# A change to a kernel

A Trainium2 kernel in raw Bass. Each change is traced through the code before it is run; then its result is given, and at the end why.

## The inputs

From the reference program:

~~~python
kernel_name = 'mk_sandwich_d2_jaxref_r8_1a3faf'
~~~

The reference program's inputs, by name, type and shape:

~~~text
L0_attn_x: float32 [1, 2048, 128]
L0_attn_WQ: float32 [128, 128]
L0_attn_WK: float32 [128, 128]
L0_attn_WV: float32 [128, 128]
L0_attn_WO: float32 [128, 128]
L0_ffn_fast_b: float32 [16, 16]
L0_ffn_w_fc: float32 [512, 128]
L0_ffn_w_proj: float32 [128, 512]
L0_ffn_u: float32 [512, 16]
L0_ffn_v: float32 [16, 128]
L0_ffn_gate: float32 []
L1_attn_W_in: float32 [512, 128]
L1_attn_conv_w: float32 [256, 1, 4]
L1_attn_conv_b: float32 [256]
L1_attn_W_x: float32 [96, 256]
L1_attn_W_dt: float32 [256, 64]
L1_attn_b_dt: float32 [256]
L1_attn_A_log: float32 [256, 16]
L1_attn_D_param: float32 [256]
L1_attn_W_out: float32 [128, 256]
L1_ffn_W: float32 [128, 128]
L1_ffn_b: float32 [128]
L1_ffn_lora_down: float32 [4, 100]
L1_ffn_lora_up: float32 [50, 4]
L1_ffn_down_aux: float32 [100, 128]
L1_ffn_up_aux: float32 [128, 50]
~~~

## The kernel

This version passes the check below. Parts that the changes do not touch are left out, as marked.

~~~python
from contextlib import ExitStack
import numpy as np
import concourse.bass as bass
from concourse import mybir
ALU = mybir.AluOpType
ACT = mybir.ActivationFunctionType
AX = mybir.AxisListType
F32 = mybir.dt.float32
BF16 = mybir.dt.bfloat16
I32 = mybir.dt.int32
P = 128
S = 2048
D = 128
HEADS, DK = 16, 8
TILES = S // P
CW = 512
CHUNKS = S // CW
TPC = CW // P
# ... lines 19 to 23 left out
HALVES = DI // P
# ... lines 25 to 29 left out
SPLIT_Q = (0, 0, 1, 1, 0, 2)
SPLIT_K = (0, 1, 0, 1, 2, 0)
ROWS = ROUND * DK
HALF = 64
NORMS = 8
# ... lines 35 to 37 left out
PAIRS = GROUPS // 2
SUBS = 32 // CPG
def build(nc, a):
    ctx = ExitStack()
    with ctx:
        def sb(name, shape, dt=F32):
            return ctx.enter_context(nc.sbuf_tensor(name, shape, dt))
        def sem(name):
            return ctx.enter_context(nc.semaphore(name))
        banks = ctx.enter_context(nc.psum_tensor("bank", [P, 8, CW], F32))
        bank = [banks[:, i, :] for i in range(8)]
# ... lines 49 to 53 left out
        xn = sb("xn", [P, 2, TPC, D])
        xT = sb("xT", [P, 4 + S])
        xTc = [xT[:, 4 + CW * c:4 + CW * (c + 1)] for c in range(CHUNKS)]
        stats = sb("stats", [P, 2 * TILES, 6])
        moments = sb("moments", [P, NORMS * TILES, 2])
        lnvar = sb("lnvar", [P, NORMS * TILES])
        rstd = sb("rstd", [P, NORMS * TILES])
        nrm = sb("nrm", [P, 2, TPC, D])
# ... lines 62 to 79 left out
        sub = xT[:, 4:].rearrange("p (i e) -> p i e", e=D)
        xc = arena_q[:, 0:4096].rearrange("p (h t) -> p h t", h=2)
        sz = arena_q[:, 4096:8192].rearrange("p (h t) -> p h t", h=2)
# ... lines 83 to 85 left out
        NB, NH, NHC = 2, 2, 4
        bu_ring = [ring[:, i:i + 2, :] for i in (0, 2)]
        h_ring = [ring[:, i:i + 2, :] for i in (4, 6)]
        hc_ring = [ring[:, i:i + 2, :] for i in (8, 10, 12, 14)]
# ... lines 90 to 97 left out
        ident = sb("ident", [P, P])
# ... lines 99 to 101 left out
        squares = sb("squares", [P, 3 * TILES])
        ones = sb("ones", [P, P])
# ... lines 104 to 107 left out
        gather = sb("gather", [P, SUBS, 32])
# ... lines 109 to 113 left out
        w_v = sb("w_v", [RANK, D])
# ... lines 115 to 125 left out
        w_l = probs[:, 1, 0, 0:D]
        b_l = sb("b_l", [1, D])
        l_down = sb("l_down", [LR, DDIM])
        l_up = sb("l_up", [UDIM, LR])
        d_aux = probs[0:DDIM, 1, 0, D:2 * D]
        u_aux = probs[:, 1, 0, 2 * D:2 * D + UDIM]
        tern_fc = attn[:, 0, :, :]
        tern_pj = attn[:, 1, :, :].rearrange("p i e -> p (i e)")
        tmp_w = nrm[:, :, :, :].rearrange("p a i e -> p a (i e)")
        scl = sb("scl", [P, 3, HT + 1])
        fcT = sb("fcT", [P, HIDDEN])
        pjT = sb("pjT", [P, HT, D])
        uT = probs[0:RANK, 1, 1, :]
        fbT = probs[0:RANK, 1, 2, 0:RANK]
        q1 = probs[0:RANK, 1, 2, D:2 * D]
# ... lines 141 to 145 left out
        woutT = sb("woutT", [P, HALVES, D])
# ... lines 147 to 151 left out
        uaT = probs[0:UDIM, 1, 2, 2 * D:3 * D]
        r1 = probs[0:LR, 1, 2, 3 * D:4 * D]
        r2 = probs[0:UDIM, 1, 3, 0:D]
        wlT = sb("wlT", [P, D])
# ... lines 156 to 158 left out
        y_a, y_b = probs[:, 0, 0:2, :], probs[:, 0, 2, :]
# ... lines 160 to 164 left out
        eps_col = sb("eps_col", [P, 1])
        h_last, h_next = sb("h_last", [P, 1]), sb("h_next", [P, 1])
        two_ones = float(np.array([0x3F803F80], np.uint32).view(np.float32)[0])
        def q_bank(c, m):
            return bank[(1 if c % 2 == 0 else 4) + m]
        def prep_bank(n):
            return bank[6 + n % 2]
        dxc_ps = banks[:, 0:2, :]
        y_ps = bank[6]
# ... lines 174 to 179 stand in the diff
            c, r = divmod(m, GROUPS)
            hf, r = divmod(r, GROUPS // HALVES)
            return c, hf, r % 4, r // 4
        bc_rows = nc.dram_tensor("bc_rows", (2 * NST, S), F32, kind="Internal").ap()
        scratch = nc.dram_tensor("split_parts", (2, 3, P, S), BF16, kind="Internal").ap()
        x_in = [sem(f"x_in{c}") for c in range(CHUNKS)]
        wqkv_in, weights_in = sem("wqkv_in"), sem("weights_in")
        N_WEIGHTS = 22
        PREP_SLOTS = 11
        consts = sem("consts")
        stats_of = [sem(f"stats{k}") for k in range(8)]
        moments_of = [sem(f"moments{k}") for k in range(8)]
        lnvar_of = [sem(f"lnvar{k}") for k in range(8)]
        rstd_of = [sem(f"rstd{k}") for k in range(8)]
        dve_step = sem("dve_step")
        act_step = sem("act_step")
        xn_done = [sem(f"xn_done{k}") for k in range(4)]
        xT_ps = [sem(f"xT_ps{k}") for k in range(4)]
        xT_done = [sem(f"xT_done{k}") for k in range(4)]
# ... lines 199 to 210 left out
        x1_done, x2_done, x3_done, x4_done = (sem(f"x{i}_done") for i in range(1, 5))
        fc_ps, relu_done, relu2_done, pj_ps = sem("fc_ps"), sem("relu_done"), sem("relu2_done"), sem("pj_ps")
        pre_ps, silu_done = sem("pre_ps"), sem("silu_done")
        dtl_ps, dtl_done, bc_kept = sem("dtl_ps"), sem("dtl_done"), sem("bc_kept")
        bc_in = [sem(f"bc_in{c}") for c in range(CHUNKS)]
        dt_ps, sp_a_done, sp_exp, sp_ln, delta_done, dxc_done = (sem(n) for n in ("dt_ps", "sp_a_done", "sp_exp", "sp_ln", "delta_done", "dxc_done"))
        bt_ps, diag_done, bm_ps, bnd_b_done, bnd_abs, bnd_exp, bnd_done = (sem(n) for n in ("bt_ps", "diag_done", "bm_ps", "bnd_b_done", "bnd_abs", "bnd_exp", "bnd_done"))
        over_done, over_ps, flag_done = sem("over_done"), sem("over_ps"), sem("flag_done")
        delta_ps, dxc_in, decay_done, bu_done, h_done, hc_done, hc_used = (
# ... lines 220 to 226 stand in the diff
        squared = {k: sem(f"squared{k}") for k in (5, 6, 7)}
        nrm_done, x_uncentred = sem("nrm_done"), sem("x_uncentred")
        unit = [(u // QUADS, u % QUADS) for u in range(UNITS)]
        pieces = [[(i, m, g) for g in range(c + 1) for i in range(TPC) for m in range(2)] for c, _ in unit]
        steps = [TPC * (c + 1) for c, _ in unit]
        piece_base = [sum(len(p) for p in pieces[:u]) for u in range(UNITS + 1)]
        step_base = [sum(steps[:u]) for u in range(UNITS + 1)]
        FIRST = 2
# ... lines 235 to 241 left out
        def piece_keys(v, p):
            i, _, g = pieces[v][p]
            return CW if g < unit[v][0] else P * (i + 1)
        def deal_pieces():
# ... lines 246 to 250 left out
            for c, n in zip([c for c, _ in unit], steps):
# ... lines 252 to 254 left out
            at, done = [], 0
            for s in range(STEPS):
                rate = max([(work[n] - work[done]) / (room[t] - room[s]) for t, n in due.items() if t > s] + [0])
                upto = done
                while upto < len(order) and (work[upto + 1] + work[upto]) / 2 - work[done] < rate * (room[s + 1] - room[s]):
                    upto += 1
                upto = max([upto] + [n for t, n in due.items() if t == s + 1])
                at.append(order[done:upto])
                done = upto
# ... lines 264 to 298 left out
        Y_AT, YOUT_AT, SQUARE5, NORM5, ADD5, SQUARE6, NORM6 = 2, 4, 4, 5, 5, 7, 8
        XT3_AT, TAKE3_AT, FIN_AT, SQUARE7, NORM7, ADD7 = 9, 9, 10, 11, 12, 12
        SUM_LAG = 3
        Q = CHUNKS * PAIRS
        block = ctx.enter_context(nc.Block())
        @block.sync
        def _(sp):
            xr = a["L0_attn_x"][0].rearrange("(i p) e -> p i e", p=P)
            for c in range(CHUNKS):
                sp.dma_start(x[:, TPC * c:TPC * (c + 1), :], xr[:, TPC * c:TPC * (c + 1), :]).then_inc(x_in[c], 16)
                if c == 0:
                    for n, w in enumerate(("WQ", "WK", "WV", "WO")):
                        sp.dma_start(w_qkvo[:, n, :], a[f"L0_attn_{w}"]).then_inc(wqkv_in, 16)
            d = lambda dst, src, **k: sp.dma_start(dst, src, **k).then_inc(weights_in, 16)
# ... lines 313 to 322 left out
            d(gate[0:RANK, :], a["L0_ffn_gate"].to_broadcast([RANK, 1]))
# ... lines 324 to 329 left out
            d(b_l[0:1, :], a["L1_ffn_b"].rearrange("(a o) -> a o", a=1))
# ... lines 331 to 334 left out
            def stack_q(c):
                for par in range(2):
                    for t in range(ROUND):
                        src = scratch[0, SPLIT_Q[t]].rearrange("(hp par d) t -> par d hp t", par=2, d=DK)[par]
                        row = HALF * par + DK * t
                        sp.dma_start(qs[row:row + DK, c % 2, :, :], src[:, :, CW * c:CW * (c + 1)]).then_inc(stacked[c], 16)
            def stack_k(c):
                for par in range(2):
                    for t in range(ROUND):
                        src = scratch[1, SPLIT_K[t]].rearrange("(hp par d) t -> par d hp t", par=2, d=DK)[par]
                        row = HALF * par + DK * t
                        sp.dma_start(ks[row:row + DK, :, CW * c:CW * (c + 1)],
                                     src[:, :, CW * c:CW * (c + 1)]).then_inc(stacked[c], 16)
            def store_parts(c):
                for m in range(2):
                    sp.wait_ge(parts_done, 2 * c + m + 1)
                    sp.dma_start(scratch[m, :, :, CW * c:CW * (c + 1)].rearrange("s p t -> p s t"),
                                 parts[:, c % 2, m, :, :]).then_inc(parts_stored[c], 16)
            store_parts(0)
            sp.wait_ge(parts_stored[0], 32)
            sp.wait_ge(pads, 2)
# ... lines 356 to 358 left out
            sp.wait_ge(parts_stored[1], 32)
            stack_q(1)
            stack_k(1)
            for u, (c, quad) in enumerate(unit):
                if u in (4, 6):
                    store_parts(u // 2)
                    sp.wait_ge(parts_stored[u // 2], 32)
                    stack_k(u // 2)
                for c2 in range(2, CHUNKS):
                    if u in next(t for t in turn_at[step_base[QUADS * (c2 - 1)]:] if t)[:1]:
                        sp.wait_ge(sT_ps, 4 * step_base[QUADS * (c2 - 1)])
                        stack_q(c2)
                sp.wait_ge(maxT_done, u + 1)
                for n in range(4):
                    row = HALF * (n % 2) + ROWS
                    sp.dma_start(qs[row:row + 3, c % 2, 2 * quad + n // 2, :],
                                 maxT[3 * n:3 * n + 3, u % 2, :]).then_inc(max_rows[u % 2], 16)
            for c in range(CHUNKS):
                t = slice(CW * c, CW * (c + 1))
                sp.wait_ge(dtl_done, c + 1)
                sp.dma_start(bc_rows[:, t], dtl[DTR:96, c % 2, :]).then_inc(bc_kept, 16)
                sp.wait_ge(bc_kept, 16 * (c + 1))
                for k, dst in enumerate((b_rep, c_rep)):
# ... lines 382 to 391 stand in the diff
                ins.then_inc(consts, 1)
                pool.wait_ge(consts, n)
            chained(nc.gpsimd.memset(ident[:], 1.0), 1)
            chained(nc.gpsimd.affine_select(out=ident[:], in_=ident[:], compare_op=ALU.is_equal, fill=0.0, base=0,
                                            pattern=[[-1, P]], channel_multiplier=1), 2)
            nc.gpsimd.memset(ones[:], 1.0).then_inc(consts, 1)
            nc.gpsimd.memset(xT[:, 0:4], 0.0).then_inc(consts, 1)
            nc.gpsimd.tensor_copy(ident_b[:], ident[:]).then_inc(consts, 1)
            nc.gpsimd.tensor_scalar(centre[:], ident[:], 1.0 / D, None, ALU.subtract).then_inc(consts, 1)
# ... lines 401 to 424 left out
            chained(nc.gpsimd.memset(gather[:], 1.0), 21)
            chained(nc.gpsimd.affine_select(out=gather[:], in_=gather[:], compare_op=ALU.is_ge, fill=0.0, base=0,
                                            pattern=[[P, SUBS], [-NST, 32]], channel_multiplier=1), 22)
            chained(nc.gpsimd.affine_select(out=gather[:], in_=gather[:], compare_op=ALU.is_ge, fill=0.0, base=NST - 1,
                                            pattern=[[-P, SUBS], [NST, 32]], channel_multiplier=-1), 23)
            for u, (c, quad) in enumerate(unit):
                if c and quad == 0:
                    pool.wait_ge(xn_done[0], CHUNKS)
                    for c2 in ((0,), (1,), (2, 3))[c - 1]:
                        for i in range(TPC * c2, TPC * (c2 + 1)):
                            ins = nc.gpsimd.tensor_scalar(x[:, i, :], x[:, i, :], moments[:, i, 0:1], None, ALU.subtract)
                        ins.then_inc(x_centred, 1)
                for j in range(TPC * c, steps[u]):
                    s_ = step_base[u] + j
                    q0 = P * (j - TPC * c)
                    for m in range(2):
                        pool.wait_ge(exp_done, 4 * s_ + 2 * m + 2)
                        now = probs[:, s_ % 3, 2 * m:2 * m + 2, q0:q0 + P]
                        nc.gpsimd.affine_select(out=now, in_=now, compare_op=ALU.is_ge, fill=0.0, base=0,
                                                pattern=[[0, 2], [1, P]], channel_multiplier=-1).then_inc(masked, 1)
            for k in range(ROUNDS):
                if in_round(k, 0):
                    for m in range(HT):
# ... lines 448 to 450 left out
                        nc.gpsimd.tensor_tensor(relu2[:, k % 2, m, :], relu[:, m, :], relu[:, m, :],
                                                ALU.mult).then_inc(relu2_done, 1)
            def clip_input(q):
                b = bu_ring[q % NB]
                pool.wait_ge(bu_done, q + 1)
# ... lines 456 to 458 left out
            for hf in range(HALVES):
                nc.gpsimd.tensor_scalar(d_diag[:, hf, :], ident[:, :], d_par[:, hf:hf + 1], None,
                                        ALU.mult).then_inc(d_ready, 1)
            def gate_y(c, hf):
                now = sz[:, hf, CW * c:CW * (c + 1)]
                n = 2 * c + hf + 1
                pool.wait_ge(y_sum, n)
                nc.gpsimd.tensor_scalar(y_a[:, hf, :], y_a[:, hf, :], 50.0, -50.0, ALU.min, ALU.max).then_inc(y_clip, 1)
                pool.wait_ge(y_clip, n)
                nc.gpsimd.tensor_tensor(now, y_a[:, hf, :], now, ALU.mult).then_inc(y_done, 1)
            def add_normed(c, n, done):
                xs = x[:, TPC * c:TPC * (c + 1), :]
                pool.wait_ge(nrm_done, n)
                nc.gpsimd.tensor_tensor(xs, xs, nrm[:, 0, :, :], ALU.add).then_inc(done, 1)
            def weigh_states(q):
                t = slice(CW * (q // PAIRS), CW * (q // PAIRS + 1))
                pool.wait_ge(h_done, 2 * (q + 1))
                if q >= NHC:
                    pool.wait_ge(hc_used, 2 * (q - NHC + 1))
                c_of_t = c_rep[:, t].rearrange("p (a t) -> p a t", a=1).to_broadcast([P, 2, CW])
                nc.gpsimd.tensor_tensor(hc_ring[q % NHC], h_ring[q % NH], c_of_t, ALU.mult).then_inc(hc_done, 1)
            clip_input(0)
            for q in range(Q):
# ... lines 482 to 484 left out
                if q + 1 < Q:
                    clip_input(q + 1)
                if q + 1 < Q:
                    weigh_states(q)
                if c and i == Y_AT:
                    gate_y(c - 1, 1)
                if i == Y_AT + PAIRS // HALVES:
                    gate_y(c, 0)
                if c and i == ADD5:
# ... lines 494 to 503 stand in the diff
            def transposed_chunk(k, c, src, dst):
                for i in range(TPC):
                    ins = tr(dst[:, P * i:P * (i + 1)], src[:, c % 2, i, :], ident[:, :])
                ins.then_inc(xT_ps[k], 1)
            def qkv(c):
                pe.wait_ge(xn_done[0], c + 1)
                if c:
                    pe.wait_ge(xT_done[0], c)
                transposed_chunk(0, c, xn, bank[0])
                pe.wait_ge(xT_done[0], c + 1)
# ... lines 514 to 519 left out
                mm(q_bank(c, 0), w_qkvo[:, 0, :], xTc[c], start=True, stop=True).then_inc(qkv_ps, 1)
                mm(q_bank(c, 1), w_qkvo[:, 1, :], xTc[c], start=True, stop=True).then_inc(qkv_ps, 1)
                for i in range(TPC):
                    ins = mm(bank[3][:, P * i:P * (i + 1)], xTc[c][:, P * i:P * (i + 1)], w_qkvo[:, 2, :],
                             start=(i == 0), stop=(i == TPC - 1), skip_group_check=True)
# ... lines 525 to 534 left out
            for m in range(HT):
                ins = tr(b0[0:RANK, P * m:P * (m + 1)], w_u[:, m, :], ident[:, :])
            ins.then_inc(prep_pe, 1)
            b1 = slot(1)
            tr(b1[0:RANK, 0:RANK], fb[:, :], ident[0:RANK, 0:RANK])
            tr(b1[0:DDIM, 32:32 + LR], l_down[:, :], ident[0:LR, 0:LR])
            tr(b1[0:LR, 64:64 + UDIM], l_up[:, :], ident[0:UDIM, 0:UDIM])
            tr(b1[:, 2 * P:2 * P + GROUPS], a_rows[:, :], ident[0:GROUPS, 0:GROUPS])
            mm(b1[0:UDIM, P:2 * P], u_aux[:, :], centre[:, :], start=True, stop=True).then_inc(prep_pe, 1)
            b2 = slot(2)
            for i in range(2):
                tr(b2[:, P * i:P * (i + 1)], w_in[:, 2 + i, :], ident[:, :])
            for i in range(2):
                ins = mm(b2[:, 2 * P + P * i:3 * P + P * i], w_out[:, P * i:P * (i + 1)], centre[:, :], start=False,
                         stop=(i == 1), skip_group_check=True)
            ins.then_inc(prep_pe, 1)
            b3 = slot(3)
            for i in range(2):
                tr(b3[:, P * i:P * i + 96], w_x[:, P * i:P * (i + 1)], ident[0:96, 0:96])
            for i in range(2):
                ins = tr(b3[0:DTR, 2 * P + P * i:3 * P + P * i], w_dt[:, i, :], ident[:, :])
# ... lines 556 to 575 left out
            mm(b7[0:LR, P:2 * P], ldT[:, :], d_aux[:, :], start=True, stop=True,
               skip_group_check=True).then_inc(prep_pe, 1)
            b8 = slot(8)
            pe.wait_ge(prep_act, 8)
            mm(b8[0:UDIM, 0:D], luT[:, :], r1[:, :], start=True, stop=True).then_inc(prep_pe, 1)
            b9 = slot(9)
            pe.wait_ge(prep_dve, 3)
            for m in range(HT):
                mm(b9[:, P * m:P * (m + 1)], tern_fc[:, m, :], ident[:, :], start=(m == 0), stop=False,
                   skip_group_check=True)
# ... lines 586 to 591 left out
            mm(b10[:, 0:D], r2[:, :], uaT[:, :], start=False, stop=True).then_inc(prep_pe, 1)
            pe.wait_ge(xT_done[0], CHUNKS)
# ... lines 594 to 641 left out
            def weigh(u, j, part):
# ... lines 643 to 653 left out
                for n in range(4):
                    ins = mm(pv_ps[32 * n:32 * n + 32, lo:hi], vaug[:, j, 4 * quad + n, :],
                             probs[:, s % 3, n, lo:hi], start=(j == 0 and part == 0),
                             stop=(j == steps[u] - 1 and part == 1), tile_position=(0, 32 * n),
                             skip_group_check=True)
# ... lines 659 to 713 left out
            def up_transpose(c):
                pe.wait_ge(xn_done[1], c + 1)
                transposed_chunk(1, c, xn, bank[0])
            def up(c):
                pe.wait_ge(xT_done[1], c + 1)
                for m in range(HT):
                    if HT * c + m >= 2:
                        pe.wait_ge(relu_done, HT * c + m - 1)
                    mm(bank[1 + m % 2], fcT[:, P * m:P * (m + 1)], xTc[c], start=True, stop=True).then_inc(fc_ps, 1)
# ... lines 723 to 731 left out
            def in_projection(c):
                pe.wait_ge(xT_done[2], c + 1)
# ... lines 734 to 741 left out
            def z_projection(c, hf):
                if c and hf == 0:
                    pe.wait_ge(diag_done, c)
                mm(bank[6 + hf], zT[:, P * hf:P * (hf + 1)], xTc[c], start=True, stop=True).then_inc(pre_ps, 1)
            def mamba_transpose(c):
                pe.wait_ge(xn_done[2], c + 1)
# ... lines 748 to 750 left out
            def x_projection(c):
                pe.wait_ge(silu_done, 4 * c + 2)
                pe.wait_ge(xT_done[1], min(c + 4, CHUNKS))
# ... lines 754 to 777 left out
            def spread(dst, src, m):
                c, hf, blk, sub = group_of(m)
                rows = slice(32 * blk, 32 * blk + 32)
                return mm(dst, sel[rows, sub, :], src[rows, hf, CW * c:CW * (c + 1)], start=True, stop=True,
                          tile_position=(32 * blk, 0))
# ... lines 783 to 787 left out
            def spread_dxc(q):
                if q:
                    pe.wait_ge(bu_done, q)
                for i in range(2):
                    spread(dxc_ps[:, i, :], dxc, 2 * q + i).then_inc(dxc_in, 1)
            def spread_both(q):
                if q >= 2:
                    pe.wait_ge(h_done, 2 * (q - 1))
                if q + 1 < Q:
                    pe.wait_ge(bu_done, q + 1)
# ... lines 798 to 800 left out
            def scan_banks_free():
                pe.wait_ge(consts, 23)
                pe.wait_ge(relu_done, HT * CHUNKS)
                pe.wait_ge(xT_done[2], CHUNKS)
# ... lines 805 to 809 left out
            def sum_states(q):
                if q % (PAIRS // HALVES) == 0 and q:
                    pe.wait_ge(y_sum, q // (PAIRS // HALVES))
                if q % (PAIRS // HALVES) == 0:
                    c, hf, _, _ = group_of(2 * q)
                    pe.wait_ge(d_ready, HALVES)
                    mm(y_ps, d_diag[:, hf, :], xc[:, hf, CW * c:CW * (c + 1)], start=True, stop=True)
                pe.wait_ge(hc_done, q + 2)
                for m in range(2 * q, 2 * q + 4):
                    _, _, blk, sub = group_of(m)
                    mm(y_ps[32 * blk:32 * blk + 32, :], gather[:, sub, :], hc_ring[m // 2 % NHC][:, m % 2, :],
                       start=False, stop=(sub == SUBS - 1), tile_position=(0, 32 * blk),
                       skip_group_check=True).then_inc(hc_used, 1)
            def out_projection(c):
                if c:
                    pe.wait_ge(nrm_done, 2 * c)
                for hf in range(HALVES):
                    pe.wait_ge(y_done, 2 * c + hf + 1)
                    for i in range(TPC):
                        t1 = CW * c + P * i
                        ins = mm(tail_ps[:, P * i:P * (i + 1)], sz[:, hf, t1:t1 + P], woutT[:, hf, :],
                                 start=(i == 0 and hf == 0), stop=(hf == HALVES - 1), skip_group_check=True)
                ins.then_inc(yout_ps, 1)
            def last_transpose(c):
                pe.wait_ge(xn_done[3], c + 1)
                transposed_chunk(3, c, xn, tail_ps)
            def last_linear(c):
                pe.wait_ge(xT_done[3], c + 1)
                mm(tail_ps, ones[0:1, :], b_l[:, :].rearrange("p (a e) -> p a e", a=1).to_broadcast([1, TPC, D]),
                   start=True, stop=True)
                for i in range(TPC):
                    ins = mm(tail_ps[:, P * i:P * (i + 1)], xTc[c][:, P * i:P * (i + 1)], wlT[:, :],
                             start=False, stop=True, skip_group_check=True)
                ins.then_inc(fin_ps, 1)
# ... lines 844 to 877 left out
            mm(tail_ps[0:1, 0:1], over[:, :], ones[:, 0:1], start=True, stop=True).then_inc(over_ps, 1)
            pe.wait_ge(flag_done, 1)
            pe.wait_ge(bnd_b_done, 2 * CHUNKS)
            for q in range(Q):
                c, i = divmod(q, PAIRS)
                if q + 1 < Q:
                    spread_both(q + 1)
                if q >= SUM_LAG and q % 2 == 1:
                    sum_states(q - SUM_LAG)
                if c and i == YOUT_AT:
                    out_projection(c - 1)
                if c and i == XT3_AT:
# ... lines 890 to 899 stand in the diff
            def ln_rstd(k, c):
                t = TILES * k + TPC * c
                act.wait_ge(moments_of[k], c + 1)
                f(lnvar[:, t:t + TPC], moments[:, t:t + TPC, 1], ACT.Ln, bias=eps_col[:, 0:1]).then_inc(lnvar_of[k], 1)
                act.wait_ge(lnvar_of[k], c + 1)
                f(rstd[:, t:t + TPC], lnvar[:, t:t + TPC], ACT.Exp, scale=-0.5).then_inc(rstd_of[k], 1)
            def take_xT(k, c, src):
                act.wait_ge(xT_ps[k], c + 1)
                f(xTc[c], src, ACT.Copy).then_inc(xT_done[k], 1)
            def square_tiles(k, c, tile_of):
                for i in range(TPC):
                    n = TILES * (k - 5) + TPC * c + i
                    ins = f(nrm[:, 1, i, :], tile_of(i), ACT.Square, accum_out=squares[:, n:n + 1])
                ins.then_inc(squared[k], 1)
            def tail_tile(i):
                return tail_ps[:, P * i:P * (i + 1)]
            def square_rstd(k, c):
                t = TILES * k + TPC * c
                n = TILES * (k - 5) + TPC * c
                act.wait_ge(squared[k], c + 1)
                f(lnvar[:, t:t + TPC], squares[:, n:n + TPC], ACT.Ln, bias=eps_col[:, 0:1],
                  scale=1.0 / D).then_inc(lnvar_of[k], 1)
                act.wait_ge(lnvar_of[k], c + 1)
                f(rstd[:, t:t + TPC], lnvar[:, t:t + TPC], ACT.Exp, scale=-0.5).then_inc(rstd_of[k], 1)
                act.wait_ge(rstd_of[k], c + 1)
            def finish_on_act(c, i):
                if i == SQUARE5:
                    act.wait_ge(yout_ps, c + 1)
# ... lines 928 to 935 stand in the diff
                        r = TILES * 5 + TPC * c + t
                        ins = f(nrm[:, 0, t, :], tail_tile(t), ACT.Copy, scale=rstd[:, r:r + 1])
                    ins.then_inc(nrm_done, 1)
                if i == SQUARE6:
                    act.wait_ge(x3_done, c + 1)
                    square_tiles(6, c, lambda t: x[:, TPC * c + t, :])
                if i == NORM6:
                    square_rstd(6, c)
                    if c >= 2:
                        act.wait_ge(xT_ps[3], c - 1)
                    for t in range(TPC):
                        r = TILES * 6 + TPC * c + t
                        ins = f(xn[:, c % 2, t, :], x[:, TPC * c + t, :], ACT.Copy, scale=rstd[:, r:r + 1])
                    ins.then_inc(xn_done[3], 1)
                if i == TAKE3_AT:
                    take_xT(3, c, tail_ps)
                if i == SQUARE7:
                    act.wait_ge(fin_ps, c + 1)
# ... lines 954 to 961 stand in the diff
                        ins = f(nrm[:, 0, t, :], tail_tile(t), ACT.Identity, scale=rstd[:, r:r + 1],
                                bias=moments[:, TPC * c + t, 0:1])
                    ins.then_inc(nrm_done, 1)
            nc.scalar.preload_act_table_set("natural_log_exp_and_others")
            act.wait_ge(eps_set, 1)
            for c in range(CHUNKS):
                ln_rstd(0, c)
            def take_qkv(c):
                take_xT(0, c, bank[0])
# ... lines 971 to 977 left out
                f(vaug[:, TPC * c:TPC * (c + 1), :, 0:DK],
                  bank[3].rearrange("p (i h d) -> p i h d", i=TPC, h=HEADS), ACT.Copy).then_inc(v_taken, 1)
# ... lines 980 to 989 left out
            f(neg_a[:, :, :], a_log[:, :, :], ACT.Exp).then_inc(act_step, 1)
# ... lines 991 to 995 left out
            f(neg_ag[:, :], b1[:, 2 * P:2 * P + GROUPS], ACT.Exp)
# ... lines 997 to 1002 left out
            took(f(woutT[:, :, :].rearrange("p h e -> p (h e)"), b2[:, 2 * P:4 * P], ACT.Copy))
# ... lines 1004 to 1017 left out
            f(q1[:, :], prep_bank(7)[0:RANK, 0:D], ACT.Copy, scale=gate[0:RANK, 0:1])
            took(f(r1[:, :], prep_bank(7)[0:LR, P:2 * P], ACT.Copy))
            act.wait_ge(prep_pe, 9)
            took(f(r2[:, :], prep_bank(8)[0:UDIM, 0:D], ACT.Copy))
# ... lines 1022 to 1049 left out
            for u, (c, _) in enumerate(unit):
                for j in range(steps[u]):
                    s_ = step_base[u] + j
                    q0 = max(0, P * (j - TPC * c))
                    for n in range(4):
# ... lines 1055 to 1057 left out
                        f(probs[:, s_ % 3, n, q0:CW], st_bank[(4 * s_ + n) % 3][:, q0:CW],
                          ACT.Exp, scale=DK ** -0.5).then_inc(exp_done, 1)
# ... lines 1060 to 1069 left out
            for k in range(ROUNDS):
                if in_round(k, 0):
# ... lines 1072 to 1075 left out
                    for m in range(HT):
# ... lines 1077 to 1079 left out
                        f(relu[:, m, :], bank[1 + m % 2], ACT.Relu).then_inc(relu_done, 1)
# ... lines 1081 to 1091 left out
                if in_round(k, 3):
                    c = k - 3
                    for hf in range(HALVES):
# ... lines 1095 to 1098 left out
                        f(bnd_a[:, hf, :], delta[:, hf, CW * c:CW * (c + 1)], ACT.Exp,
                          scale=a_max[:, hf:hf + 1]).then_inc(bnd_exp, 1)
# ... lines 1101 to 1106 left out
                if in_round(k, 2):
                    c = k - 2
                    t = slice(CW * c, CW * (c + 1))
                    nc.scalar.preload_act_table_set("silu_and_others")
                    for hf in range(HALVES):
                        act.wait_ge(pre_ps, 4 * c + hf + 1)
                        f(xc[:, hf, t], bank[4 + hf], ACT.Silu, bias=conv_b[:, hf:hf + 1]).then_inc(silu_done, 1)
                    act.wait_ge(pre_ps, 4 * c + 3)
                    f(sz[:, 0, t], bank[6], ACT.Silu).then_inc(silu_done, 1)
# ... lines 1116 to 1120 left out
                    f(dtl[:, c % 2, :], bank[0][0:96, :], ACT.Copy).then_inc(dtl_done, 1)
                    act.wait_ge(pre_ps, 4 * c + 4)
                    f(sz[:, 1, t], bank[7], ACT.Silu).then_inc(silu_done, 1)
                    nc.scalar.preload_act_table_set("natural_log_exp_and_others")
                    for hf in range(HALVES):
                        act.wait_ge(sp_a_done, 2 * c + hf + 1)
                        f(sp_b[:, hf, :], sp_a[:, hf, :], ACT.Exp).then_inc(sp_exp, 1)
                    for hf in range(HALVES):
                        act.wait_ge(sp_exp, 2 * c + hf + 1)
                        f(sp_a[:, hf, :], sp_b[:, hf, :], ACT.Ln, bias=1.0).then_inc(sp_ln, 1)
            def decay(q):
                for m in (2 * q, 2 * q + 1):
                    c, hf, blk, sub = group_of(m)
                    g = GROUPS // HALVES * hf + SUBS * blk + sub
                    act.wait_ge(delta_ps, m + 1)
                    f(decay_bank(m), decay_bank(m), ACT.Exp, scale=neg_ag[:, g:g + 1]).then_inc(decay_done, 1)
            def keep_last(q):
# ... lines 1138 to 1141 left out
                f(carry[:, r:r + 2], h_ring[q % NH][:, :, CW - 1], ACT.Copy).then_inc(carry_done, 1)
            def take_y(c, hf):
                act.wait_ge(hc_used, GROUPS * c + GROUPS // HALVES * (hf + 1))
                if c:
                    act.wait_ge(y_done, 2 * c + hf - 1)
                f(y_a[:, hf, :], y_ps, ACT.Copy).then_inc(y_sum, 1)
            decay(0)
            for q in range(Q):
                c, i = divmod(q, PAIRS)
                if q + 1 < Q:
                    decay(q + 1)
                if c and i == Y_AT:
                    take_y(c - 1, 1)
                if i == Y_AT + PAIRS // HALVES:
                    take_y(c, 0)
                if c:
# ... lines 1158 to 1165 stand in the diff
            step = [0]
            def chained(ins):
                ins.then_inc(dve_step, 1)
                step[0] += 1
                dve.wait_ge(dve_step, step[0])
            def ln_stats(k, c, tile_of):
                t = TILES * k + TPC * c
                for i in range(TPC):
                    ins = v.bn_stats(stats[:, t % (2 * TILES) + i, :], tile_of(i))
                ins.then_inc(stats_of[k], 1)
                dve.wait_ge(stats_of[k], c + 1)
                for i in range(TPC):
                    ins = v.bn_aggr(moments[:, t + i, :], stats[:, t % (2 * TILES) + i, :])
                ins.then_inc(moments_of[k], 1)
            def normalised(k, c, tile_of, out):
                t = TILES * k + TPC * c
                dve.wait_ge(rstd_of[k], c + 1)
                for i in range(TPC):
                    ins = v.tensor_scalar(out[:, c % 2, i, :], tile_of(i), moments[:, t + i, 0:1],
                                          rstd[:, t + i:t + i + 1], ALU.subtract, ALU.mult)
# ... lines 1186 to 1192 left out
            def pre_norm(k, j, c):
                if c >= 2:
                    dve.wait_ge(xT_ps[j], c - 1)
                normalised(k, c, x_tile(c), attn if j == 2 else xn).then_inc(xn_done[j], 1)
            def post_norm(k, c, tile_of, done):
                t = TILES * k + TPC * c
                dve.wait_ge(rstd_of[k], c + 1)
                for i in range(TPC):
                    xs = x[:, TPC * c + i, :]
                    ins = v.scalar_tensor_tensor(xs, tile_of(i), rstd[:, t + i:t + i + 1], xs, ALU.mult, ALU.add)
                ins.then_inc(done, 1)
                dve.wait_ge(done, c + 1)
            v.memset(eps_col[:, :], EPS).then_inc(eps_set, 1)
# ... lines 1206 to 1263 left out
            def piece_max(w_, p):
                c, _ = unit[w_]
# ... lines 1266 to 1283 left out
            def take_heads(u):
# ... lines 1285 to 1290 left out
                v.tensor_tensor(attn[:, c % 2, :, 32 * quad:32 * quad + 32].rearrange("p i (n d) -> p i n d", n=4),
                                o[:, :, :, 0:DK],
                                rsum[:, u % 2, :, :].rearrange("p i (n a) -> p i n a", a=1).to_broadcast([P, TPC, 4, DK]),
                                ALU.mult).then_inc(attn_done, 1)
# ... lines 1295 to 1306 left out
            def centre_rows():
                v.bn_stats(w_stats[:, 0, :], w_qkvo[:, 3, :])
                v.bn_stats(w_stats[0:1, 1, :], b_l[:, :]).then_inc(w_stat, 1)
# ... lines 1310 to 1314 left out
                v.tensor_scalar(b_l[:, :], b_l[:, :], w_mean[0:1, 1, 0:1], None, ALU.subtract).then_inc(w_centred, 1)
# ... lines 1316 to 1334 left out
            def scan_input(q):
# ... lines 1336 to 1342 left out
                v.tensor_tensor(bu_ring[q % NB], dxc_ps, b_of_t, ALU.mult).then_inc(bu_done, 1)
# ... lines 1344 to 1357 left out
            def take_delta(c):
# ... lines 1359 to 1362 left out
                for hf in range(HALVES):
                    t = slice(CW * c, CW * (c + 1))
                    dve.wait_ge(delta_done, 2 * c + hf + 1)
                    v.tensor_tensor(dxc[:, hf, t], delta[:, hf, t], xc[:, hf, t], ALU.mult).then_inc(dxc_done, 1)
            def bound_input(c):
                dve.wait_ge(bm_ps, c + 1)
                for hf in range(HALVES):
                    dve.wait_ge(dxc_done, 2 * c + hf + 1)
                    v.tensor_tensor(bnd_b[:, hf, :], dxc[:, hf, CW * c:CW * (c + 1)], bmax_bank(c),
                                    ALU.mult).then_inc(bnd_b_done, 1)
            def bound_scan(c):
                dve.wait_ge(bnd_abs, 2 * c + HALVES)
                chained(v.tensor_scalar(bnd_h[:, :, :], bnd_h[:, :, :], 10.0, None, ALU.min))
                for hf in range(HALVES):
                    dve.wait_ge(bnd_exp, 2 * c + hf + 1)
                    ins = v.tensor_tensor_scan(bnd_b[:, hf, :], bnd_a[:, hf, :], bnd_h[:, hf, :],
                                               bnd_c[:, hf:hf + 1] if c else 0.0, ALU.mult, ALU.add)
# ... lines 1380 to 1383 left out
            for k in range(ROUNDS):
# ... lines 1385 to 1392 left out
                if in_round(k, 1):
                    dve.wait_ge(pj_ps, k)
                    ln_stats(3, k - 1, ps_tile(bank[3]))
                    post_norm(3, k - 1, ps_tile(bank[3]), x2_done)
# ... lines 1397 to 1412 left out
            v.tensor_copy(over_i[:, :], tail_ps[0:1, 0:1]).then_inc(flag_done, 1)
            dve.wait_ge(flag_done, 1)
            sure = dve.value_load(over_i[0:1, 0:1])
            def ready_for_scan(m):
                q = m // 2
                dve.wait_ge(clip_done, q + 1)
                dve.wait_ge(decay_done, m + 1)
                if q >= NH:
                    dve.wait_ge(hc_done, q - NH + 1)
# ... lines 1422 to 1447 stand in the diff
                    if 2 <= q + 1 < Q:
                        scan_input(q + 1)
                    for m in (2 * q, 2 * q + 1):
# ... lines 1451 to 1463 stand in the diff
            def clipped_scan(m):
                h, dec, bu = h_ring[m // 2 % NH][:, m % 2, :], decay_bank(m), bu_ring[m // 2 % NB][:, m % 2, :]
                dve.drain()
                v.tensor_copy(h_last[:, :], start_of(m))
                dve.drain()
                with dve.Fori(0, CW) as i:
                    v.scalar_tensor_tensor(h_next[:, :], dec[:, bass.ds(i, 1)], h_last[:, 0:1], bu[:, bass.ds(i, 1)],
                                           ALU.mult, ALU.add)
                    dve.drain()
# ... lines 1473 to 1487 left out
def kernel(**inputs):
# ... lines 1489 to 1497 left out
    aps["out"] = nc.dram_tensor("out_x", (1, S, D), F32, kind="ExternalOutput").ap()
    build(nc, aps)
    return run(nc, [arrays], core_ids=[0]).results[0]["out_x"]
~~~

## The check

Each version is built for the chip and then run in the instruction-level simulator with its race detector on. The run must end, and the outputs must be finite and agree with the reference within bounds. A version can fail by a data race, a semaphore race, a deadlock, NaN or inf, wrong values, a read of memory that it has not written, or a refusal by the build. The simulator fills memory that was never written with NaN and refuses most reads of bytes that still belong to an earlier tile. The race detector takes semaphore waits and drains, with what follows from them, as order. Queue order serves between TensorE's matmuls and transposes, except in the row-tile case below; on another engine it does not order a compute instruction's write after an earlier compute instruction's read, whatever the distance. It also counts as data races, when nothing orders them, two engines on one PSUM bank and 32-partition quadrant, reads included; two matmuls from different row tiles of one tiling mode into one bank and quadrant; and two Pool instructions in which different Q7 cores both read or both write the same 16 partitions, the cores being counted from each operand's start partition. A wait on an engine's compute instruction covers its earlier compute instructions. Most reads of SBUF or PSUM bytes last written under another tensor's name are refused, padding included.

## Change 1, to the kernel above

~~~diff
--- before.py
+++ after.py
@@ -174,6 +174,9 @@
         tail_ps = bank[7]
         def bmax_bank(c):
             return bank[1] if c < CHUNKS - 1 else bank[6]
+        LAST, PART = CHUNKS - 1, TPC // 2
+        def part_tiles(g):
+            return [(i, TPC * LAST + i) for i in range(PART * g, PART * (g + 1))]
         def decay_bank(m):
             return bank[2 + m % 4]
         def group_of(m):
@@ -220,7 +223,7 @@
             sem(n) for n in ("delta_ps", "dxc_in", "decay_done", "bu_done", "h_done", "hc_done", "hc_used"))
         y_done, yout_ps, fin_ps, stored = (sem(n) for n in ("y_done", "yout_ps", "fin_ps", "stored"))
         clip_done, carry_set, carry_done, y_sum, y_clip = (sem(n) for n in ("clip_done", "carry_set", "carry_done", "y_sum", "y_clip"))
-        d_ready = sem("d_ready")
+        d_ready, last_weighed = sem("d_ready"), sem("last_weighed")
         eps_set = sem("eps_set")
         masked = sem("masked")
         w_stat, w_centred, x_centred = sem("w_stat"), sem("w_centred"), sem("x_centred")
@@ -382,10 +385,14 @@
                     rows = bc_rows[NST * k:NST * (k + 1), t].rearrange("(a n) t -> a n t", a=1)
                     sp.dma_start(dst[:, t], rows.to_broadcast([CPG, NST, CW])).then_inc(bc_in[c], 16)
             outr = a["out"][0].rearrange("(i p) e -> p i e", p=P)
-            for c in range(CHUNKS):
+            for c in range(LAST):
                 sp.wait_ge(x4_done, c + 1)
                 sp.dma_start(outr[:, TPC * c:TPC * (c + 1), :], x[:, TPC * c:TPC * (c + 1), :]).then_inc(stored, 16)
-            sp.wait_ge(stored, 16 * CHUNKS)
+            for g in range(2):
+                t = TPC * LAST + PART * g
+                sp.wait_ge(x4_done, LAST + g + 1)
+                sp.dma_start(outr[:, t:t + PART, :], x[:, t:t + PART, :]).then_inc(stored, 16)
+            sp.wait_ge(stored, 16 * (LAST + 2))
         @block.gpsimd
         def _(pool):
             def chained(ins, n):
@@ -494,10 +501,11 @@
                     add_normed(c - 1, 2 * (c - 1) + 1, x3_done)
                 if c and i == ADD7:
                     add_normed(c - 1, 2 * (c - 1) + 2, x4_done)
-            pool.wait_ge(xn_done[3], CHUNKS)
-            for i in range(S // P - TPC, S // P):
-                ins = nc.gpsimd.tensor_scalar(x[:, i, :], x[:, i, :], moments[:, i, 0:1], None, ALU.add)
-            ins.then_inc(x_uncentred, 1)
+            for g in range(2):
+                pool.wait_ge(xn_done[3], LAST + g + 1)
+                for _, n in part_tiles(g):
+                    ins = nc.gpsimd.tensor_scalar(x[:, n, :], x[:, n, :], moments[:, n, 0:1], None, ALU.add)
+                ins.then_inc(x_uncentred, 1)
         @block.tensor
         def _(pe):
             mm, tr = pe.matmul, pe.transpose
@@ -890,10 +898,43 @@
                     last_transpose(c - 1)
                 if c and i == FIN_AT:
                     last_linear(c - 1)
-            sum_states(Q - 2)
-            out_projection(CHUNKS - 1)
-            last_transpose(CHUNKS - 1)
-            last_linear(CHUNKS - 1)
+            def last_sums(q):
+                if q < Q - 1:
+                    pe.wait_ge(hc_done, Q - 1)
+                else:
+                    pe.wait_ge(last_weighed, 1)
+                for m in range(2 * q, 2 * q + 2):
+                    _, _, blk, sub = group_of(m)
+                    mm(y_ps[32 * blk:32 * blk + 32, :], gather[:, sub, :], hc_ring[m // 2 % NHC][:, m % 2, :],
+                       start=False, stop=True, tile_position=(0, 32 * blk),
+                       skip_group_check=True).then_inc(hc_used, 1)
+            def last_projection(hf, tiles):
+                for i, n in tiles:
+                    ins = mm(tail_ps[:, P * i:P * (i + 1)], sz[:, hf, P * n:P * (n + 1)], woutT[:, hf, :],
+                             start=(i == 0 and hf == 0), stop=(hf == HALVES - 1), skip_group_check=True)
+                return ins
+            last_sums(Q - 2)
+            last_sums(Q - 1)
+            pe.wait_ge(nrm_done, 2 * LAST)
+            pe.wait_ge(y_done, 2 * LAST + 1)
+            last_projection(0, part_tiles(0) + part_tiles(1))
+            pe.wait_ge(bu_done, Q)
+            mm(bank[1], ones[0:1, :], b_l[:, :].rearrange("p (a e) -> p a e", a=1).to_broadcast([1, TPC, D]),
+               start=True, stop=True)
+            for g in range(2):
+                pe.wait_ge(y_done, 2 * LAST + g + 2)
+                last_projection(1, part_tiles(g)).then_inc(yout_ps, 1)
+            for g in range(2):
+                pe.wait_ge(xn_done[3], LAST + g + 1)
+                for i, _ in part_tiles(g):
+                    ins = tr(bank[0][:, P * i:P * (i + 1)], xn[:, LAST % 2, i, :], ident[:, :])
+                ins.then_inc(xT_ps[3], 1)
+            for g in range(2):
+                pe.wait_ge(xT_done[3], LAST + g + 1)
+                for i, _ in part_tiles(g):
+                    ins = mm(bank[1][:, P * i:P * (i + 1)], xTc[LAST][:, P * i:P * (i + 1)], wlT[:, :],
+                             start=False, stop=True, skip_group_check=True)
+                ins.then_inc(fin_ps, 1)
         @block.scalar
         def _(act):
             f = nc.scalar.activation
@@ -928,8 +969,6 @@
                     square_tiles(5, c, tail_tile)
                 if i == NORM5:
                     square_rstd(5, c)
-                    if c == CHUNKS - 1:
-                        return
                     if c:
                         act.wait_ge(x4_done, c)
                     for t in range(TPC):
@@ -954,8 +993,6 @@
                     square_tiles(7, c, tail_tile)
                 if i == NORM7:
                     square_rstd(7, c)
-                    if c == CHUNKS - 1:
-                        return
                     act.wait_ge(x3_done, c + 1)
                     for t in range(TPC):
                         r = TILES * 7 + TPC * c + t
@@ -1158,8 +1195,27 @@
                     finish_on_act(c - 1, i)
                 if c < CHUNKS - 1:
                     keep_last(q)
-            for i in range(SQUARE5, NORM7 + 1):
-                finish_on_act(CHUNKS - 1, i)
+            def last_rstd(k, g, tile_of):
+                for i, n in part_tiles(g):
+                    s = TILES * (k - 5) + n
+                    ins = f(nrm[:, 1, i, :], tile_of(i, n), ACT.Square, accum_out=squares[:, s:s + 1])
+                ins.then_inc(squared[k], 1)
+                n = part_tiles(g)[0][1]
+                s, t = TILES * (k - 5) + n, TILES * k + n
+                act.wait_ge(squared[k], LAST + g + 1)
+                f(lnvar[:, t:t + PART], squares[:, s:s + PART], ACT.Ln, bias=eps_col[:, 0:1],
+                  scale=1.0 / D).then_inc(lnvar_of[k], 1)
+                act.wait_ge(lnvar_of[k], LAST + g + 1)
+                f(rstd[:, t:t + PART], lnvar[:, t:t + PART], ACT.Exp, scale=-0.5).then_inc(rstd_of[k], 1)
+            for g in range(2):
+                act.wait_ge(yout_ps, LAST + g + 1)
+                last_rstd(5, g, lambda i, n: tail_ps[:, P * i:P * (i + 1)])
+            for g in range(2):
+                act.wait_ge(x3_done, LAST + g + 1)
+                last_rstd(6, g, lambda i, n: x[:, n, :])
+            for g in range(2):
+                act.wait_ge(fin_ps, LAST + g + 1)
+                last_rstd(7, g, lambda i, n: bank[1][:, P * i:P * (i + 1)])
         @block.vector
         def _(dve):
             v = nc.vector
@@ -1422,26 +1478,45 @@
                     dve.wait_ge(carry_done, min(q - NH + 1, Q - PAIRS))
             def start_of(m):
                 return carry[:, m % GROUPS:m % GROUPS + 1]
-            def last_clip():
+            def last_gate():
                 dve.wait_ge(hc_used, GROUPS * CHUNKS)
-                v.tensor_scalar(y_b, y_ps, 50.0, -50.0, ALU.min, ALU.max).then_inc(y_clip, 1)
-            def last_gate():
-                now = sz[:, 1, CW * (CHUNKS - 1):]
-                dve.wait_ge(y_clip, 2 * CHUNKS)
-                v.tensor_tensor(now, y_b, now, ALU.mult).then_inc(y_done, 1)
+                for g in range(2):
+                    t = slice(CW // 2 * g, CW // 2 * (g + 1))
+                    now = sz[:, 1, CW * LAST + t.start:CW * LAST + t.stop]
+                    v.tensor_scalar(y_b[:, t], y_ps[:, t], 50.0, -50.0, ALU.min, ALU.max).then_inc(y_clip, 1)
+                    dve.wait_ge(y_clip, 2 * LAST + 1 + g + 1)
+                    v.tensor_tensor(now, y_b[:, t], now, ALU.mult).then_inc(y_done, 1)
             def last_weigh():
                 q = Q - 1
                 dve.wait_ge(h_done, 2 * Q)
                 dve.wait_ge(hc_used, 2 * (q - NHC + 1))
                 c_of_t = c_rep[:, S - CW:].rearrange("p (a t) -> p a t", a=1).to_broadcast([P, 2, CW])
-                v.tensor_tensor(hc_ring[q % NHC], h_ring[q % NH], c_of_t, ALU.mult).then_inc(hc_done, 1)
-            def last_add(k, done):
-                for i in range(TPC):
-                    n = TILES * k + S // P - TPC + i
-                    xs = x[:, S // P - TPC + i, :]
-                    ins = v.scalar_tensor_tensor(xs, tail_ps[:, P * i:P * (i + 1)], rstd[:, n:n + 1], xs,
+                v.tensor_tensor(hc_ring[q % NHC], h_ring[q % NH], c_of_t, ALU.mult).then_inc(last_weighed, 1)
+            def last_add(k, g, src, done):
+                for i, n in part_tiles(g):
+                    r = TILES * k + n
+                    ins = v.scalar_tensor_tensor(x[:, n, :], src[:, P * i:P * (i + 1)], rstd[:, r:r + 1], x[:, n, :],
                                                  ALU.mult, ALU.add)
                 ins.then_inc(done, 1)
+            def last_chunk():
+                last_gate()
+                for g in range(2):
+                    dve.wait_ge(rstd_of[5], LAST + g + 1)
+                    last_add(5, g, tail_ps, x3_done)
+                for g in range(2):
+                    dve.wait_ge(rstd_of[6], LAST + g + 1)
+                    for i, n in part_tiles(g):
+                        r = TILES * 6 + n
+                        ins = v.tensor_scalar(xn[:, LAST % 2, i, :], x[:, n, :], rstd[:, r:r + 1], None, ALU.mult)
+                    ins.then_inc(xn_done[3], 1)
+                for g in range(2):
+                    t = slice(CW // 2 * g, CW // 2 * (g + 1))
+                    dve.wait_ge(xT_ps[3], LAST + g + 1)
+                    v.tensor_copy(xTc[LAST][:, t], bank[0][:, t]).then_inc(xT_done[3], 1)
+                for g in range(2):
+                    dve.wait_ge(rstd_of[7], LAST + g + 1)
+                    dve.wait_ge(x_uncentred, g + 1)
+                    last_add(7, g, bank[1], x4_done)
             def steps_of_scan(scan):
                 for q in range(Q):
                     c, i = divmod(q, PAIRS)
@@ -1451,13 +1526,7 @@
                         ready_for_scan(m)
                         scan(m)
                 last_weigh()
-                last_clip()
-                last_gate()
-                dve.wait_ge(rstd_of[5], CHUNKS)
-                last_add(5, x3_done)
-                dve.wait_ge(rstd_of[7], CHUNKS)
-                dve.wait_ge(x_uncentred, 1)
-                last_add(7, x4_done)
+                last_chunk()
             def plain_scan(m):
                 v.tensor_tensor_scan(h_ring[m // 2 % NH][:, m % 2, :], decay_bank(m), bu_ring[m // 2 % NB][:, m % 2, :],
                                      start_of(m), ALU.mult, ALU.add).then_inc(h_done, 1)
~~~

### Trace

1. The hunks, in order.
 - Constants: `LAST` = 3, `PART` = 2. `part_tiles(0)` = [(0,12),(1,13)], `part_tiles(1)` = [(2,14),(3,15)].
 - Semaphore `last_weighed` is added.
 - sync: the last chunk is stored in two halves, gated by `x4_done` 4 and 5.
 - Pool: the mean add of x tiles 12-15 is split, gated by `xn_done[3]` 4 and 5, and raises `x_uncentred` twice.
 - TensorE tail: `last_sums` on bank 6; projection into bank 7 (`tail_ps`); bias and linear into bank 1; transposes into bank 0. `yout_ps`, `xT_ps[3]` and `fin_ps` each rise once per half.
 - ScalarE: two early returns are removed, and `last_rstd` per half reads bank 7, then x, then bank 1.
 - VectorE: gate, adds, `xn` scaling and `xT` copy per half; the last weighing raises `last_weighed`.

2. Do the stores count right? Chunks 0 to 2 give 48, the two halves 32, total 80. The final wait is `16 * (LAST + 2)` = 80. `x4_done` gets 3 from Pool and 2 from VectorE, matching waits 4 and 5. This closes.

3. `y_clip` and `y_done`: can the VectorE increments stand in for a Pool one? Pool's `gate_y` makes 7 of each (chunks 0 to 2 both halves, chunk 3 half 0). VectorE then adds 8 and 9. `last_gate` waits for `y_clip` 8 and 9, and TensorE waits for `y_done` 7, 8, 9. VectorE starts only after `hc_used` reaches `GROUPS * CHUNKS`, which needs `last_sums(Q - 2)`, and that waits for `hc_done` Q-1. Those increments are all Pool's, since VectorE now raises `last_weighed` instead. Pool issues `weigh_states(Q - 2)` after `gate_y(3, 0)`, so the wait covers it. No mix of increments can pass early.

4. `last_sums`: does `hc_used` reach its total? The loop's last call is at q = Q-1, `sum_states(Q - 4)`, covering m = 2Q-8 to 2Q-5. `last_sums(Q - 2)` adds m = 2Q-4 and 2Q-3, and `last_sums(Q - 1)` adds 2Q-2 and 2Q-1. Here m = 2Q-6 and 2Q-5 belong to pair Q-3, and m = 2Q-8 and 2Q-7 to pair Q-4, so every m is counted once. The changed `stop=True` has no hardware effect by the Trainium skill's PSUM page. The final pair waits for `last_weighed`, raised by VectorE's product. Closed.

5. Is bank 1 free for the bias matmul? `dxc_ps` is banks 0 and 1, last read by `scan_input(Q - 1)`, which raises `bu_done` to Q. The matmul stands after `pe.wait_ge(bu_done, Q)`, and the bank 0 transposes come later on the same queue. `start=True` sets the bits of all 512 columns, so the later `start=False` matmuls add onto the bias. The bias and linear matmuls, TensorE's own writes, keep queue order. Closed.

6. Is bank 7 free for the first projection? `pe.wait_ge(nrm_done, 2 * LAST)` waits for 6, the last being `NORM7` of chunk 2, after its squares and scaled copies of `tail_ps`. Half 0 uses `start` at i = 0 only, clearing the bank once; the other tiles find clear bits and overwrite. Half 1 adds. The arithmetic is right.

7. The bank 7 handoff, g = 0 then g = 1. TensorE runs:
 `pe.wait_ge(y_done, 2 * LAST + g + 2)`
 `last_projection(1, part_tiles(g)).then_inc(yout_ps, 1)`
 Trip g = 0 waits for 8, writes columns 0 to 255 of bank 7, and `yout_ps` becomes 4. Trip g = 1 waits for 9 and writes columns 256 to 511 of the same bank, all 128 partitions.
 ScalarE runs `act.wait_ge(yout_ps, LAST + g + 1)`, at g = 0 waiting for 4, then squares `tail_ps[:, P * i:P * (i + 1)]` for i = 0, 1. These are reads of bank 7, quadrants 0 to 3.
 Is there an order between those reads and the second write? The write depends on `y_done` 9, which VectorE raises after `y_clip` 9. `last_gate` holds no wait on ScalarE between its two trips. TensorE waits on nothing from ScalarE there. In the other direction ScalarE waits for 4, which the g = 1 matmuls do not take part in. So the reads and the writes are unordered.

8. Do disjoint columns excuse it? They do not: the Trainium skill's PSUM page says a collision is by bank and 32-partition quadrant, whatever the columns, and that the guard must be by bank. The check counts two engines on one bank and quadrant likewise. This is a data race. Timing makes a real overlap plausible too: the second VectorE clip and product on 256 columns take some hundreds of nanoseconds, about the time in which the first projection finishes and ScalarE starts its squares.

9. The same bank next, ScalarE against VectorE. After `rstd_of[5]` reaches 4, VectorE runs `last_add(5, 0, tail_ps, x3_done)`, reading bank 7. ScalarE has only to see `yout_ps` 5 before squaring tiles 2 and 3 of bank 7. Neither waits for the other's half. A read against a read counts, so this is a second race.

10. Bank 0. TensorE transposes g = 0 after `xn_done[3]` 4 and g = 1 after 5. VectorE issues both `xn` scalings before the copy loop, so does the queue order separate them? The copy `v.tensor_copy(xTc[LAST][:, t], bank[0][:, t])` at g = 0 waits for `xT_ps[3]` 4, given by the first two transposes only. The g = 1 transposes wait for `xn_done[3]` 5, which may already be met. They write bank 0 with no wait for that copy. Third race.

11. Bank 1. The g = 1 linear matmuls wait for `xT_done[3]` 5 from VectorE, while ScalarE squares bank 1 from `fin_ps` 4. Unordered again, and `last_add(7, 0, bank[1], x4_done)` meets ScalarE's g = 1 squares the same way.

12. Could a deadlock come first? The waits run gate, projection, `rstd_of[5]`, `x3_done`, `rstd_of[6]`, `xn_done[3]`, transposes, copies, linear, `rstd_of[7]`, final add. `x_uncentred` 1 and 2 come from Pool after `xn_done[3]` 4 and 5, both raised earlier by VectorE. No cycle appears. The removed returns fired only at chunk 3, and `finish_on_act` is now called for chunks 0 to 2 alone, so nothing is lost there.

13. Pool's uncentring writes x while its old readers must be done: `xn_done[3]` covers VectorE's read, and ScalarE's square of the same tile precedes `rstd_of[6]`. The final add waits for `x_uncentred`. The values stay right.

14. Weighing: counts and arithmetic hold, operands are legal and nothing is unwritten. The certain fault is the halving of work inside one PSUM bank. The first met is bank 7, second projection half against ScalarE's squares of the first half, with banks 7, 0 and 1 repeating it afterwards. The forecast is a data race reported as a PSUM bank conflict.

Verdict before the run: it fails with a data race (chance of passing: 4 in 100).

### Result

The version failed with a data race.

~~~text
PsumBankConflict: PSUM bank conflict (core 0): Activation READ(bank) and the earlier PE WRITE(bank) both use PSUM bank 7, partitions 0-31, and nothing orders them: the earlier instruction is PE instruction #3967 and engine Activation is only synchronized with PE instructions through #3965.
Prior Instruction I-6761 :  PE Matmult out=[dt.float32@bank_set+3968:[[4096, 128], [1, 128]]] in=[dt.float32@woutT_set+128:[[256, 128], [1, 128]], dt.float32@arena_q_set+8064:[[8192, 128], [1, 128]]] start_tensor_calc=False stop_tensor_calc=True tile_size=(128, 128) tile_position=(0, 0)  update:S[yout_ps]++1
Current Instruction I-9665 : ACT Activation wait:S[yout_ps]>=4 out=[dt.float32@nrm_set+512:[[1024, 128], [1, 128]], dt.float32@squares_set+12:[[48, 128], [1, 1]]] in=[dt.float32@bank_set+3584:[[4096, 128], [1, 128]], 0, 1, 0] func=ActivationFunctionType.Square 
~~~

## Trying a fix

Step 7 found it: PE #3967 writes offset 3968 (bank 7, tile 3, `hf` = 1), while Activation, waiting for `yout_ps` 4, squares offset 3584 (tile 0), ordered only through #3965, tile 1. Steps 9 to 11 name the sibling races, so each half needs its own bank.

~~~diff
--- before.py
+++ after.py
@@ -178,4 +178,7 @@
         def part_tiles(g):
             return [(i, TPC * LAST + i) for i in range(PART * g, PART * (g + 1))]
+        half5_ps = (bank[7], bank[2])
+        half_xT_ps = (bank[0], bank[3])
+        half7_ps = (bank[1], bank[4])
         def decay_bank(m):
             return bank[2 + m % 4]
@@ -911,6 +914,6 @@
             def last_projection(hf, tiles):
                 for i, n in tiles:
-                    ins = mm(tail_ps[:, P * i:P * (i + 1)], sz[:, hf, P * n:P * (n + 1)], woutT[:, hf, :],
-                             start=(i == 0 and hf == 0), stop=(hf == HALVES - 1), skip_group_check=True)
+                    ins = mm(half5_ps[i // PART][:, P * i:P * (i + 1)], sz[:, hf, P * n:P * (n + 1)], woutT[:, hf, :],
+                             start=(i % PART == 0 and hf == 0), stop=(hf == HALVES - 1), skip_group_check=True)
                 return ins
             last_sums(Q - 2)
@@ -920,6 +923,7 @@
             last_projection(0, part_tiles(0) + part_tiles(1))
             pe.wait_ge(bu_done, Q)
-            mm(bank[1], ones[0:1, :], b_l[:, :].rearrange("p (a e) -> p a e", a=1).to_broadcast([1, TPC, D]),
-               start=True, stop=True)
+            for half in half7_ps:
+                mm(half, ones[0:1, :], b_l[:, :].rearrange("p (a e) -> p a e", a=1).to_broadcast([1, TPC, D]),
+                   start=True, stop=True)
             for g in range(2):
                 pe.wait_ge(y_done, 2 * LAST + g + 2)
@@ -928,10 +932,10 @@
                 pe.wait_ge(xn_done[3], LAST + g + 1)
                 for i, _ in part_tiles(g):
-                    ins = tr(bank[0][:, P * i:P * (i + 1)], xn[:, LAST % 2, i, :], ident[:, :])
+                    ins = tr(half_xT_ps[g][:, P * i:P * (i + 1)], xn[:, LAST % 2, i, :], ident[:, :])
                 ins.then_inc(xT_ps[3], 1)
             for g in range(2):
                 pe.wait_ge(xT_done[3], LAST + g + 1)
                 for i, _ in part_tiles(g):
-                    ins = mm(bank[1][:, P * i:P * (i + 1)], xTc[LAST][:, P * i:P * (i + 1)], wlT[:, :],
+                    ins = mm(half7_ps[g][:, P * i:P * (i + 1)], xTc[LAST][:, P * i:P * (i + 1)], wlT[:, :],
                              start=False, stop=True, skip_group_check=True)
                 ins.then_inc(fin_ps, 1)
@@ -1210,5 +1214,5 @@
             for g in range(2):
                 act.wait_ge(yout_ps, LAST + g + 1)
-                last_rstd(5, g, lambda i, n: tail_ps[:, P * i:P * (i + 1)])
+                last_rstd(5, g, lambda i, n: half5_ps[g][:, P * i:P * (i + 1)])
             for g in range(2):
                 act.wait_ge(x3_done, LAST + g + 1)
@@ -1216,5 +1220,5 @@
             for g in range(2):
                 act.wait_ge(fin_ps, LAST + g + 1)
-                last_rstd(7, g, lambda i, n: bank[1][:, P * i:P * (i + 1)])
+                last_rstd(7, g, lambda i, n: half7_ps[g][:, P * i:P * (i + 1)])
         @block.vector
         def _(dve):
@@ -1503,5 +1507,5 @@
                 for g in range(2):
                     dve.wait_ge(rstd_of[5], LAST + g + 1)
-                    last_add(5, g, tail_ps, x3_done)
+                    last_add(5, g, half5_ps[g], x3_done)
                 for g in range(2):
                     dve.wait_ge(rstd_of[6], LAST + g + 1)
@@ -1513,9 +1517,9 @@
                     t = slice(CW // 2 * g, CW // 2 * (g + 1))
                     dve.wait_ge(xT_ps[3], LAST + g + 1)
-                    v.tensor_copy(xTc[LAST][:, t], bank[0][:, t]).then_inc(xT_done[3], 1)
+                    v.tensor_copy(xTc[LAST][:, t], half_xT_ps[g][:, t]).then_inc(xT_done[3], 1)
                 for g in range(2):
                     dve.wait_ge(rstd_of[7], LAST + g + 1)
                     dve.wait_ge(x_uncentred, g + 1)
-                    last_add(7, g, bank[1], x4_done)
+                    last_add(7, g, half7_ps[g], x4_done)
             def steps_of_scan(scan):
                 for q in range(Q):
~~~

Each half's bank passes between engines only through its own waits. Banks 2, 3 and 4 were decay banks; `last_weighed`, raised after `h_done` 2Q, frees them before the first projection. Bank 2 gets its own `start` at i = 2, and bank 4 its own bias. Counts stay unchanged. The remaining risk is an older use in left-out lines, or an SBUF or semaphore race that the first message hid. Chance of passing: 84 in 100.

The patched version passed the check.

The run confirms that separate banks remove the reported conflict and that nothing further shows; it was not run on a chip. It cures the fault and keeps the halving. Its price is the use of banks 2, 3 and 4 and one more bias matmul. "so each half needs its own bank" is too strong: waits between the halves would also order them. The hunks for bank 7, which serve steps 7 and 9, were not run without those for banks 0 and 1 of steps 10 and 11. The printed lines show no further place to mend.

## Why change 1 failed

Two engines may not use one PSUM bank and 32-partition quadrant unordered, whatever the columns and reads included. The check states this, and the Trainium skill's PSUM page says to guard by bank × quadrant, not by address. Before the change, `yout_ps` rose once, after the whole projection, and VectorE read only after `rstd_of[5]` covered all four tiles.

A chip would be harmed whenever the accesses overlap: that page gives error status 1004 and wrong data for colliding reads. How often they overlap is not run.

The trace in hindsight. The forecast was right. Step 7 decided it, with step 8 dismissing the disjoint-columns excuse. The recounted values hold: `y_done` 7, 8, 9; `yout_ps` 4 and 5; stores 48 + 32 = 80; m up to 2Q-1.

Steps 9, 10 and 11 name further conflicts in banks 7, 0 and 1. They follow from the code, but no run showed them, since the check stopped at the first; the patched version gives each half its own bank there too. Step 3's claim that `weigh_states(Q - 2)` follows `gate_y(3, 0)` rests on the size of `PAIRS`, whose inputs are left out. The loop index must reach `ADD7` = 12, so `PAIRS` is at least 13 and `Y_AT + PAIRS // HALVES` comes before `PAIRS - 2`; the claim holds. Step 8's "some hundreds of nanoseconds" is an estimate.

To carry over. When work on one PSUM tile is split into halves so that engines overlap, check whether one engine can write or read one half while another touches the other half: disjoint columns of a bank and quadrant still conflict, so each half needs its own bank or a wait.
